# A change to a kernel

A Trainium2 kernel in Tile for eight cores. Each change is traced through the code before it is run; then its result is given, and at the end why.

## The inputs

From the reference program:

~~~python
kernel_name = 'mk_metaformer_d1_conv_nchw384_r4_bbacc4'
~~~

The reference program's inputs, by name, type and shape, before any split over the cores:

~~~text
x: bfloat16 [4, 96, 56, 56]
L0_conv_xl: bfloat16 [1]
L0_conv_qkv_w: bfloat16 [288, 96]
L0_conv_proj_w: bfloat16 [96, 96]
L0_conv_proj_b: bfloat16 [96]
L0_ffn_gate_w: bfloat16 [96, 4]
L0_ffn_gate_b: bfloat16 [4]
L0_ffn_w1: bfloat16 [4, 96, 384]
L0_ffn_b1: bfloat16 [4, 384]
L0_ffn_w2: bfloat16 [4, 384, 96]
L0_ffn_b2: bfloat16 [4, 96]
~~~

## The kernel

This version passes the check below.

~~~python
import numpy as np
import ml_dtypes
import concourse.bass as bass
import concourse.tile as tile
from concourse import mybir
from concourse.libnrt import PhysicalAddress, ArmIdentity
from concourse.replica_groups import get_dma_mask_from_physical
F32 = mybir.dt.float32
BF16 = mybir.dt.bfloat16
ALU = mybir.AluOpType
ACT = mybir.ActivationFunctionType
AX = mybir.AxisListType
C = 96
NT = 16
P = 128
NW = 49
WARM = (6, 1, 8, 2, 6, 4, 0, 1, 5, 0, 4, 3, 1, 2, 1, 0, (0, 0, 0), 0)
def input_shard_spec():
    return {"x": (("core_a", "core_b"), None, "hbm", None)}
def window0(i):
    return min(2 * (i % 4), 5)
def _consts():
    cols = {}
    parts = []
    off = 0
    def add(name, a):
        nonlocal off
        full = np.zeros((128, a.shape[1]), np.float32)
        full[: a.shape[0]] = a
        cols[name] = (off, off + a.shape[1], a.shape[0])
        off += a.shape[1]
        parts.append(full)
    add("c96", 96.0 * np.eye(96) - 1.0)
    add("ident", np.eye(128))
    add("ones", np.ones((128, 1)))
    cols["early"] = (0, off, 128)
    hd = np.arange(96) // 12
    add("hm", (hd[:, None] == np.arange(8)[None, :]).astype(np.float32))
    add("dg", (np.arange(52)[:, None] // 4 == np.arange(13)[None, :]).astype(np.float32))
    p = np.arange(P)
    mask, p7, vm = [], [], []
    for i in range(NT):
        w = 2 * (i % 4) + p // 64
        ok = (w < 7) & ((i < 12) | (p % 64 < 32))
        k = window0(i) + np.arange(12) % 4
        w = np.minimum(w, 6)[:, None]
        mask.append(np.where((k >= w) & (k <= w + 2), 0.0, -1e30))
        vm.append(ok[:, None].astype(np.float32))
        p7.append((ok[:, None] & (w == np.arange(7))) / 64.0)
    add("p7", np.concatenate(p7, 1))
    add("vm", np.concatenate(vm, 1))
    add("mask", np.concatenate(mask, 1))
    g = np.zeros((6, 9))
    g[1:6, 1:8] = 1
    add("ing", g.reshape(1, 54))
    return np.concatenate(parts, 1).astype(ml_dtypes.bfloat16), cols
def kernel(tc, ins, outs):
    nc = tc.nc
    out = outs[0]
    arr, cols = _consts()
    NCC = arr.shape[1]
    ctab = nc.inline_tensor(arr, name="consttab")
    x_d = ins["x"][0].rearrange("c h w -> c (h w)")
    by_logical = {ArmIdentity(q, n=128).logical: ArmIdentity(q, n=128).pa for q in range(128)}
    with tc.sbuf_pool(name="sb", bufs=1) as sb, tc.psum_pool(name="ps", bufs=1) as ps, (
        tc.manual_schedule(
            engines={
                mybir.EngineType.PE, mybir.EngineType.Activation, mybir.EngineType.DVE,
                mybir.EngineType.Pool,
            }
        )
    ):
        nc.scalar.preload_act_table_set("natural_log_exp_and_others")
        def bank(b, name, shape, dt=F32):
            return ps.tile(shape, dt, name=name, offset=2048 * b)
        def opened(recv):
            cm = tc.collective(
                replica_groups=[list(range(8))], shared_outs=[recv], sems=1,
                alternate_barrier_sems=True,
            )
            return cm, cm.__enter__()
        def swap(block, recv, pairs):
            cm, col = block
            (sem,) = col.sems
            for arm in tc.SwitchCoreId([mybir.EngineType.Pool], n=128):
                rank = arm.logical % 8
                peer = by_logical[arm.logical - rank + (rank ^ 1)]
                for to, of in pairs:
                    col.remote_dma(
                        to, of, remote_sem=sem, pid=peer.pnc, routing_id=peer.rid,
                        dma_engine_mask=get_dma_mask_from_physical(
                            arm.pa.phys, peer.phys
                        ),
                    )
                n = bin(get_dma_mask_from_physical(peer.phys, arm.pa.phys)).count("1")
                col.wait_inc(sem, n * len(pairs), acquire=[recv])
            cm.__exit__(None, None, None)
        sfr = sb.tile([C, 2, 7], F32, name="sfr")
        first_swap = opened(sfr[:])
        wz = sb.tile([128, 512], BF16, name="wz")
        nc.vector.memset(wz[:], 0.0)
        def warm(n, cols=512, b=7):
            w = bank(b, "warm", [128, 512])
            for _ in range(n):
                nc.tensor.matmul(
                    w[:, 0:cols], wz[:, 0:128], wz[:, 0:cols], start=True, stop=True
                )
        warm(6)
        XN = sb.tile([C, 1568], BF16, name="XN")
        cst = sb.tile([128, NCC], BF16, name="cst")
        ne = cols["early"][1]
        nc.sync.dma_start(out=XN[:, 0:784], in_=x_d[:, 0:784])
        nc.scalar.dma_start(out=XN[:, 784:], in_=x_d[:, 784:])
        nc.sync.dma_start(out=cst[:, :ne], in_=ctab[:, 0:ne])
        nc.scalar.dma_start(out=cst[:, ne:], in_=ctab[:, ne:])
        def cc(name, rows=None):
            a, b, r = cols[name]
            return cst[: (rows or r), a:b]
        qkvw = sb.tile([C, 3, C], BF16, name="qkvw")
        qv = ins["L0_conv_qkv_w"].rearrange("(h s d) c -> s h d c", s=3, d=12)
        pw = sb.tile([C, C], BF16, name="pw")
        gwt = sb.tile([C, 4], BF16, name="gwt")
        pbt = sb.tile([C, 1], BF16, name="pbt")
        gbt = sb.tile([128, 4], BF16, name="gbt")
        nc.sync.dma_start(out=gwt[:], in_=ins["L0_ffn_gate_w"][:, :])
        for s in range(3):
            nc.sync.dma_start(out=qkvw[:, s, :], in_=qv[s])
        nc.sync.dma_start(out=pw[:], in_=ins["L0_conv_proj_w"][:, :])
        nc.sync.dma_start(out=pbt[:], in_=ins["L0_conv_proj_b"].rearrange("(c o) -> c o", o=1))
        nc.sync.dma_start(
            out=gbt[:],
            in_=ins["L0_ffn_gate_b"].rearrange("(o e) -> o e", o=1).broadcast_to([128, 4]),
        )
        W1 = sb.tile([C + 1, 4, 384], BF16, name="W1")
        nc.sync.dma_start(out=W1[0:C], in_=ins["L0_ffn_w1"].rearrange("e d h -> d e h"))
        nc.sync.dma_start(
            out=W1[C : C + 1], in_=ins["L0_ffn_b1"].rearrange("(o e) h -> o e h", o=1)
        )
        W2 = sb.tile([128, 4, 3, C], BF16, name="W2")
        for e in range(4):
            nc.sync.dma_start(
                out=W2[:, e], in_=ins["L0_ffn_w2"][e].rearrange("(k p) d -> p k d", p=128)
            )
        B2 = sb.tile([65, C], BF16, name="B2")
        nc.gpsimd.memset(B2[:], 0.0)
        nc.sync.dma_start(
            out=B2[:52], in_=ins["L0_ffn_b2"][:, :].unsqueeze(0).broadcast_to([13, 4, C])
        )
        pid_sp = nc.sync.partition_id()
        pid_dve = nc.vector.partition_id()
        half = pid_dve % 2
        other = (pid_dve + 1) % 2
        def const(name, v):
            t = sb.tile([128, 1], F32, name=name)
            nc.vector.memset(t[:], v)
            return t
        eps1 = const("eps1", 1e-6)
        eps2 = const("eps2", 1e-5)
        sfp = sb.tile([C, 6, 9], BF16, name="sfp")
        nc.vector.memset(sfp[:], 0.0)
        XO = sb.tile([C, 1664], BF16, name="XO")
        AT = sb.tile([65, 1664], BF16, name="AT")
        sq2 = sb.tile([C, 1664], BF16, name="sq2")
        TT = sb.tile([C + 1, 1568], BF16, name="TT")
        nc.vector.memset(AT[:], 0.0)
        nc.gpsimd.memset(XO[:, 1568:], 0.0)
        xcs = sb.tile([P, NT, 128], BF16, name="xcs")
        xn = sb.tile([P, NT, 128], BF16, name="xn")
        sq1 = sb.tile([C, 2048], BF16, name="sq1")
        XT = sb.tile([C, 2048], BF16, name="XT")
        for t in (XT, sq1):
            nc.gpsimd.memset(
                t[:, 0:1536].rearrange("c (q y) -> c q y", y=512)[:, :, 448:512], 0.0
            )
            nc.gpsimd.memset(t[:, 1536:], 0.0)
        nc.gpsimd.memset(xcs[:, :, 96:128], 0.0)
        nc.gpsimd.memset(xn[:, :, 96:128], 0.0)
        ones = sb.tile([P, 128], BF16, name="ones")
        nc.gpsimd.memset(ones[:], 1.0)
        Sown = sb.tile([C, 7, 2, 7], F32, name="Sown")
        nc.gpsimd.memset(Sown[:], 0.0)
        Srec = sb.tile([C, 7, 2, 7], F32, name="Srec")
        nc.gpsimd.memset(Srec[:, 0:2], 0.0)
        igt = sb.tile([C, 105], BF16, name="igt")
        nc.gpsimd.memset(igt[:, 104:105], 1.0)
        Ad = sb.tile([P, 4 * 234], BF16, name="Ad")
        nc.gpsimd.memset(Ad[:], 0.0)
        nc.gpsimd.tensor_copy(igt[:, 0:96], cc("ident")[:C, :C])
        Wvm = sb.tile([C, 8, C], BF16, name="Wvm")
        nc.gpsimd.tensor_tensor(
            Wvm[:],
            qkvw[:, 2, :].unsqueeze(1).broadcast_to([C, 8, C]),
            cc("hm").unsqueeze(2).broadcast_to([C, 8, C]),
            ALU.mult,
        )
        qm = sb.tile([C, 9, 36], BF16, name="qm")
        aT = sb.tile([NW, 8, 6, 9], BF16, name="aT")
        po = sb.tile([65, 105], BF16, name="po")
        poc = sb.tile([65, C], BF16, name="poc")
        MT = sb.tile([65, 128], BF16, name="MT")
        GR = ((0, 448), (448, 896), (896, 1344), (1344, 1568))
        offs = (half * 1120, half * 224 + 448, other * 672 + 224)
        last = (other * 1344 + half * 168, other * 1400)
        def windows(t, q):
            if q < 3:
                return t[:, 512 * q : 512 * q + 448]
            return t[:, 1536:1984].rearrange("c (w y) -> c w y", y=64)[:, :, 0:32]
        def by_window(ap):
            return ap.rearrange("c (r w k) -> c w r k", w=7, k=8)
        for q in range(3):
            nc.vector.tensor_copy(
                windows(XT, q).rearrange("c (w r k) -> c w r k", w=7, k=8),
                by_window(XN[:, bass.ds(offs[q], 448)]),
            )
        dst = windows(XT, 3).rearrange("c w (r k) -> c w r k", k=8)
        for r0, r1 in ((0, 1), (1, 4)):
            nc.vector.tensor_copy(
                dst[:, :, r0:r1], by_window(XN[:, bass.ds(last[r0], 56 * (r1 - r0))])
            )
        rs = sb.tile([P, NT], F32, name="rs")
        lnv = sb.tile([P, NT], F32, name="lnv")
        prs = sb.tile([P, NT, 7], BF16, name="prs")
        pss = bank(5, "pss", [128, NT])
        def tiles(q):
            return range(4 * q, 4 * q + 4)
        def ssum(q):
            for i in tiles(q):
                nc.tensor.matmul(
                    pss[:, i : i + 1], sq1[:, i * P : i * P + P], cc("ones")[:C, :],
                    start=True, stop=True,
                )
        def chan(q):
            a, b = GR[q]
            pxc = bank(q % 3, "pxc", [C, 512])[:, 0 : b - a]
            if q == 3:
                pxc = pxc.rearrange("c (w y) -> c w y", w=7)
            nc.tensor.matmul(pxc, cc("c96", C), windows(XT, q), start=True, stop=True)
            nc.scalar.activation(windows(sq1, q), pxc, ACT.Square, scale=1.0 / 96.0)
        def toks(q):
            n = len(tiles(q))
            pxt = bank((3, 4, 6, 3)[q], "pxt", [128, 512])[:, 0 : 96 * n].rearrange(
                "p (t c) -> p t c", c=96
            )
            for t, i in enumerate(tiles(q)):
                nc.tensor.matmul(
                    pxt[:, t, :], XT[:, i * P : i * P + P], cc("c96", C),
                    start=True, stop=True,
                )
            dst = xcs[:, 4 * q : 4 * q + n, 0:96]
            if q == 2:
                nc.scalar.activation(dst, pxt, ACT.Copy, scale=1.0 / 96.0)
            else:
                nc.vector.tensor_scalar(dst, pxt, 1.0 / 96.0, None, ALU.mult)
        chan(0)
        chan(1)
        toks(0)
        chan(2)
        ssum(0)
        toks(1)
        chan(3)
        ssum(1)
        toks(2)
        toks(3)
        ssum(2)
        ssum(3)
        pgc = bank(1, "pgc", [C, 4])
        nc.tensor.matmul(pgc[:], cc("c96", C), gwt[:], start=True, stop=True)
        psw = bank(2, "psw", [C, 2, C])
        for s in range(2):
            nc.tensor.matmul(
                psw[:, s, :], qkvw[:, s, :], cc("ident")[:C, :C], start=True, stop=True
            )
        nc.scalar.activation(lnv[:], pss[:P], ACT.Ln, bias=eps1[:P], scale=1.0 / 96.0)
        nc.scalar.activation(rs[:], lnv[:], ACT.Exp, scale=-0.5)
        nc.scalar.copy(igt[:, 96:100], pgc[:])
        warm(WARM[0], 256)
        nc.vector.tensor_tensor(
            prs[:],
            cc("p7").rearrange("p (t k) -> p t k", k=7),
            rs[:].unsqueeze(2).broadcast_to([P, NT, 7]),
            ALU.mult,
        )
        nc.gpsimd.tensor_tensor(
            xn[:, 8:16, 0:96], xcs[:, 8:16, 0:96],
            rs[:, 8:16].unsqueeze(2).broadcast_to([P, 8, 96]), ALU.mult,
        )
        def normalize(t0, t1):
            for i in range(t0, t1):
                nc.scalar.activation(
                    xn[:, i, 0:96], xcs[:, i, 0:96], ACT.Copy, scale=rs[:, i : i + 1]
                )
        normalize(0, 3)
        psf = [bank((6, 0)[j], "psf", [128, 14]) for j in range(2)]
        for j, qs in enumerate(((3, 2), (1, 0))):
            for q in qs:
                for i in tiles(q):
                    nc.tensor.matmul(
                        psf[j][:, 7 * (q % 2) : 7 * (q % 2) + 7], xcs[:, i, :], prs[:, i, :],
                        start=(i in (12, 4)), stop=True, skip_group_check=True,
                    )
        sfs = sb.tile([C, 2, 7], F32, name="sfs")
        nc.vector.tensor_copy(sfs[:], psf[0][:C].rearrange("c (a b) -> c a b", b=7))
        swap(first_swap, sfr[:], [(sfr[:], sfs[:])])
        nc.scalar.copy(sfp[:, 1:3, 1:8], psf[1][:C].rearrange("c (a b) -> c a b", b=7))
        nc.vector.tensor_copy(sfp[:, 3, 1:8], sfs[:, 0, :])
        second_swap = opened(Srec[:, 2:7])
        normalize(3, 8)
        for t in (qm, aT, po, poc, MT):
            nc.gpsimd.memset(t[:], 0.0)
        nc.gpsimd.memset(sq2[:, 1568:], 0.0)
        nc.gpsimd.memset(TT[C : C + 1, :], 1.0)
        nc.vector.tensor_tensor(igt[:, 100:104], pgc[:], igt[:, 96:100], ALU.subtract)
        rss = sb.tile([P, NT], F32, name="rss")
        nc.vector.tensor_scalar(rss[:], rs[:], float(C) ** -0.5, None, ALU.mult)
        WV = sb.tile([C, 8, 105], BF16, name="WV")
        warm(WARM[1], 256)
        NE = 105
        E = sb.tile([P, NT, 12], F32, name="E")
        sm = sb.tile([P, NT], F32, name="sm")
        rsum = sb.tile([P, NT], F32, name="rsum")
        mx = sb.tile([P, NT], F32, name="mx")
        d = sb.tile([P, NT, 12], F32, name="d")
        HG = ((0, 8), (8, 16))
        def masks(g):
            t0, t1 = HG[g]
            pl = bank(3 + g, "pl", [128, 512])[:, 0 : 12 * (t1 - t0)]
            nc.tensor.matmul(
                pl, cc("ident")[:P, :], cc("mask")[:, 12 * t0 : 12 * t1],
                start=True, stop=True, skip_group_check=True,
            )
            return pl
        def logits(g, pl):
            t0, t1 = HG[g]
            pl3 = pl.rearrange("p (t k) -> p t k", k=12)
            for i in range(t0, t1):
                q = i // 4
                nc.tensor.matmul(
                    pl3[:, i - t0, :],
                    XT[:, i * P : i * P + P],
                    sfp[:, q : q + 3, window0(i) : window0(i) + 4],
                    start=False, stop=True, skip_group_check=True,
                )
            return pl3[:P]
        pl1 = masks(1)
        pl0 = logits(0, masks(0))
        psp = bank(0, "psp", [C, NE])
        nc.tensor.matmul(psp[:], pw[:], igt[:], start=True, stop=True)
        psb = bank(1, "psb", [1, NE])
        nc.tensor.matmul(psb[:], pbt[:], igt[:], start=True, stop=True)
        g0, g1 = (slice(a, b) for a, b in HG)
        nc.vector.tensor_reduce(mx[:, g0], pl0, AX.X, ALU.max)
        nc.vector.tensor_tensor(sfp[:, 4, 1:8], sfs[:, 1, :], sfr[:, 1, :], ALU.add)
        nc.vector.tensor_copy(sfp[:, 5, 1:8], sfr[:, 0, :])
        warm(WARM[9], 256)
        pl1 = logits(1, pl1)
        def b12(a):
            return a.unsqueeze(2).broadcast_to([P, a.shape[1], 12])
        def shift(gs, pl3):
            nc.vector.tensor_tensor(d[:, gs, :], pl3, b12(mx[:, gs]), ALU.subtract)
        def scale(gs):
            nc.vector.tensor_tensor(d[:, gs, :], d[:, gs, :], b12(rss[:, gs]), ALU.mult)
            nc.scalar.activation(E[:, gs, :], d[:, gs, :], ACT.Exp)
        band = Ad[:].rearrange("p (q y) -> p q y", y=234)[:, :, 0:224].rearrange(
            "p q (t k) -> p q t k", k=56
        )[:, :, :, 0:27].rearrange("p q t (r c) -> p q t r c", c=9)[:, :, :, :, 0:4]
        def norm_rows(q0, q1):
            for q in range(q0, q1):
                g = slice(4 * q, 4 * q + 4)
                nc.vector.tensor_tensor(
                    band[:, q],
                    E[:, g, :].rearrange("p t (r c) -> p t r c", c=4),
                    rsum[:, g].unsqueeze(2).unsqueeze(3).broadcast_to([P, 4, 3, 4]),
                    ALU.mult,
                )
        pSA = bank(5, "pSA", [128, 2, 64])
        def sums(t0, t1):
            for v in range(2):
                for i in range(t0, t1):
                    q, t = i // 4, i % 4
                    st = window0(i)
                    one = (
                        ones[:] if q < 3 and t < 3
                        else cc("vm")[:, i : i + 1].broadcast_to([P, 128])
                    )
                    nc.tensor.matmul(
                        pSA[:, v, 9 * q : 9 * q + 27].rearrange("p (r c) -> p r c", c=9)[
                            :, :, st : st + 4
                        ],
                        xn[:, i, :] if v == 0 else one,
                        band[:, q, t],
                        start=(i == 0 and v == 0), stop=True, skip_group_check=True,
                    )
        shift(g0, pl0)
        scale(g0)
        nc.vector.tensor_reduce(mx[:, g1], pl1, AX.X, ALU.max)
        wT = sb.tile([C, 2, C], BF16, name="wT")
        nc.scalar.copy(wT[:], psw[:])
        pT = sb.tile([C, NE], BF16, name="pT")
        nc.scalar.copy(pT[:], psp[:])
        pbe = sb.tile([1, NE], BF16, name="pbe")
        nc.scalar.copy(pbe[:], psb[:])
        warm(WARM[2], 256)
        pwvs = []
        for g in range(2):
            pwv = bank((2, 0)[g], "pwv", [C, 4, NE])
            for h in range(4):
                nc.tensor.matmul(
                    pwv[:, h, :], Wvm[:, 4 * g + h, :], pT[:], start=True, stop=True
                )
            pwvs.append(pwv)
        warm(WARM[15], 256)
        shift(g1, pl1)
        nc.vector.tensor_reduce(sm[:, g0], E[:, g0, :], AX.X, ALU.add)
        scale(g1)
        nc.vector.reciprocal(rsum[:, g0], sm[:, g0])
        norm_rows(0, 2)
        sums(0, 8)
        nc.vector.tensor_reduce(sm[:, g1], E[:, g1, :], AX.X, ALU.add)
        nc.vector.reciprocal(rsum[:, g1], sm[:, g1])
        warm(WARM[14], 256)
        for q in (2, 3):
            norm_rows(q, q + 1)
            sums(4 * q, 4 * q + 4)
        for g in range(2):
            nc.scalar.copy(WV[:, 4 * g : 4 * g + 4, :], pwvs[g][:])
        inner = (
            pSA[:C, :, 0:54].rearrange("c v (a b) -> c a v b", b=9)[:, 1:6, :, 1:8]
        )
        Ssend = sb.tile([C, 5, 2, 7], F32, name="Ssend")
        nc.vector.tensor_copy(Ssend[:, ::-1], inner)
        def place_xo(k0, k1):
            parts = GR[:3] + ((1344, 1400), (1400, 1568))
            for (a, b), off in zip(parts[k0:k1], (offs + last)[k0:k1]):
                nc.vector.tensor_copy(XO[:, a:b], XN[:, bass.ds(off, b - a)])
        place_xo(0, 3)
        swap(second_swap, Srec[:, 2:7], [(Srec[:, 2:7], Ssend[:])])
        nc.scalar.copy(Sown[:, 0:5, 0, :], inner[:, :, 0, :])
        nc.scalar.activation(Sown[:, 0:5, 1, :], inner[:, :, 1, :], ACT.Copy, bias=1e-12)
        B2blk = sb.tile([65, 13, C], BF16, name="B2blk")
        nc.gpsimd.tensor_tensor(
            B2blk[:],
            B2[:].unsqueeze(1).broadcast_to([65, 13, C]),
            cc("dg", 65).unsqueeze(2).broadcast_to([65, 13, C]),
            ALU.mult,
        )
        for g in range(2):
            ptr = bank((6, 0)[g], "ptr", [54, 1024], BF16)
            for t in range(8):
                i = 8 * g + t
                lo = 225 * (i // 4) + 56 * (i % 4) - window0(i)
                nc.tensor.transpose(
                    ptr[:, t * P : t * P + P], Ad[:, lo : lo + 54], cc("ident")
                )
            for q in (2 * g, 2 * g + 1):
                rows = 4 if q == 3 else 8
                nc.scalar.copy(
                    by_window(AT[:54, GR[q][0] : GR[q][1]]),
                    ptr[:, 512 * (q % 2) : 512 * (q % 2) + 448].rearrange(
                        "k (w r c) -> k w r c", w=7, c=8
                    )[:, :, 0:rows, :],
                )
        warm(WARM[4], 256)
        St = sb.tile([C, 7, 2, 7], F32, name="St")
        nc.vector.tensor_tensor(St[:], Sown[:], Srec[:], ALU.add)
        ra = sb.tile([C, 7, 7], F32, name="ra")
        nc.vector.reciprocal(ra[:], St[:, :, 1, :])
        sft = sb.tile([C, 7, 7], BF16, name="sft")
        nc.vector.tensor_tensor(sft[:], St[:, :, 0, :], ra[:], ALU.mult)
        sfl = sft[:].rearrange("c a b -> c (a b)")
        pq = bank(1, "pq", [C, 35])
        pk = bank(2, "pk", [C, NW])
        nc.tensor.matmul(pq[:], wT[:, 0, :], sfl[:, 0:35], start=True, stop=True)
        nc.tensor.matmul(pk[:], wT[:, 1, :], sfl, start=True, stop=True)
        HGR = ((0, 3), (3, 6), (6, 8))
        for h0, h1 in HGR:
            nc.vector.scalar_tensor_tensor(
                qm[:, h0:h1, 0:35],
                pq[:].unsqueeze(1).broadcast_to([C, h1 - h0, 35]),
                12.0 ** -0.5,
                cc("hm")[:, h0:h1].unsqueeze(2).broadcast_to([C, h1 - h0, 35]),
                ALU.mult, ALU.mult,
            )
        kb = sb.tile([C, NW], BF16, name="kb")
        nc.scalar.copy(kb[:], pk[:])
        VP8 = sb.tile([NW, 8, NE], BF16, name="VP8")
        def values(g):
            pvp = bank((3, 4)[g], "pvp", [NW, 4, NE])
            nc.tensor.matmul(
                pvp[:].rearrange("n h o -> n (h o)"), sfl,
                WV[:, 4 * g : 4 * g + 4, :].rearrange("c h o -> c (h o)"),
                start=True, stop=True,
            )
            return pvp
        G = 108
        pvps = [values(0)]
        plg = []
        for i in range(3):
            plg.append(bank((5, 7, 1)[i], f"plg{i}", [G, NW]))
            nc.tensor.matmul(
                plg[i][:], qm[:, 3 * i : 3 * i + 3, :].rearrange("c a b -> c (a b)"), kb[:],
                start=True, stop=True, skip_group_check=True,
            )
        pvps.append(values(1))
        warm(WARM[17], 256, 6)
        NTK = 13
        LCH = (
            (0, 512), (512, 1024), (1024, 1536), (1536, 1568), (1024, 1152), (1152, 1536)
        )
        CH = ((0, 512), (512, 896), (896, 1144), (1144, 1400), (1400, 1568))
        TL = [(128 * t, 128) for t in range(8)] + [
            (1024, 120), (1144, 128), (1272, 128), (1400, 84), (1484, 84)
        ]
        CT = ((0, 4), (4, 7), (7, 9), (9, 11), (11, 13))
        L = [bank(k, f"L{k}", [C, 512]) for k in range(3)]
        sx = bank(6, "sx", [128, 512])
        pg = sx[:, 0:117].rearrange("p (t g) -> p t g", g=9)
        pxd = sx[:C, 128:160]
        pxs = [L[0][:], L[1][:], L[2][:], pxd]
        def rewarm(n):
            for _ in range(n):
                nc.tensor.matmul(
                    sx[:, 256:512], wz[:, 0:128], wz[:, 0:256], start=False, stop=True,
                    skip_group_check=True,
                )
        def spread_heads(i):
            n = (3, 3, 2)[i]
            src = pats[i][:].rearrange("n (h m) -> n h m", m=36)[:, 0:n, 0:35].rearrange(
                "n h (a b) -> n h a b", b=7
            )
            eng = nc.vector.tensor_copy if i < 2 else nc.scalar.copy
            eng(aT[:, 3 * i : 3 * i + n, 1:6, 1:8], src)
        place_xo(3, 5)
        amx = sb.tile([G, 3], F32, name="amx")
        ae = sb.tile([G, 3, NW], F32, name="ae")
        asm = sb.tile([G, 3], F32, name="asm")
        at = sb.tile([G, 3, NW], BF16, name="at")
        pats = []
        for i in range(3):
            nc.vector.tensor_reduce(amx[:, i : i + 1], plg[i][:], AX.X, ALU.max, negate=True)
            nc.scalar.activation(
                ae[:, i, :], plg[i][:], ACT.Exp, bias=amx[:, i : i + 1],
                accum_out=asm[:, i : i + 1],
            )
        for g in range(2):
            nc.scalar.copy(VP8[:, 4 * g : 4 * g + 4, :], pvps[g][:])
        rewarm(WARM[5])
        def residual(k):
            a, b = LCH[k]
            nc.tensor.matmul(pxs[k], cc("c96", C), XO[:, a:b], start=True, stop=False)
        for i in range(3):
            nc.vector.reciprocal(asm[:, i : i + 1], asm[:, i : i + 1])
            nc.vector.tensor_scalar(
                at[:, i, :], ae[:, i, :], asm[:, i : i + 1], None, ALU.mult
            )
        for i in range(3):
            pats.append(bank((5, 7, 3)[i], "pat", [NW, G], BF16))
            nc.tensor.transpose(pats[i][:], at[:, i, :], cc("ident")[:G, :G])
            rewarm(WARM[16][i])
            if i == 1:
                residual(0)
        for i in range(3):
            spread_heads(i)
        ppo = bank(4, "ppo", [54, NE])
        nc.tensor.matmul(ppo[:], cc("ing"), pbe[:], start=True, stop=False)
        for h in range(8):
            nc.tensor.matmul(
                ppo[:], aT[:, h].rearrange("n a b -> n (a b)"), VP8[:, h, :],
                start=False, stop=(h == 7),
            )
        residual(2)
        residual(1)
        rewarm(WARM[7])
        nc.vector.tensor_scalar(
            poc[:54], ppo[:, 0:96], 96.0, ppo[:, 104:105], ALU.mult, ALU.subtract
        )
        nc.scalar.copy(po[:54], ppo[:])
        H = [sb.tile([128, 3, 512], BF16, name=f"h{j}") for j in range(3)]
        bigs = {}
        def bigat(i):
            return i % 2 if i < 17 else (2, 1, 0)[i - 17]
        def hidden(i, k, e):
            a, b = CH[k]
            if i == 0:
                parts = [
                    bank(0, "big", [128, 512]), bank(1, "big", [128, 2, 512])
                ]
                bigs[0] = big = parts
            elif k < 2:
                bigs[i] = big = bank(3 * (i % 2), "big", [128, 3, 512])
            else:
                bigs[i] = big = bank(2 * bigat(i), "bigs", [128, 4, 256])[:, 0:3]
            for j in range(3):
                dst = big[:, j, 0 : b - a] if i else (
                    parts[0][:] if j == 0 else parts[1][:, j - 1, :]
                )
                nc.tensor.matmul(
                    dst, W1[:, e, j * 128 : (j + 1) * 128], TT[:, a:b],
                    start=True, stop=True,
                )
        def first_half(i, k, e):
            n = CH[k][1] - CH[k][0]
            if i not in bigs:
                hidden(i, k, e)
            h = H[i % 3]
            if i == 0:
                nc.scalar.activation(h[:, 1:, :], bigs[0][1][:], ACT.Gelu)
            else:
                nc.scalar.activation(h[:, :, 0:n], bigs[i][:, :, 0:n], ACT.Gelu)
            return h
        for k in (0, 1, 2):
            a, b = LCH[k]
            nc.tensor.matmul(pxs[k], poc[:], AT[:, a:b], start=False, stop=True)
        x2c = sb.tile([C, 1568], BF16, name="x2c")
        def center(k):
            a, b = LCH[k]
            nc.vector.tensor_scalar(x2c[:, a:b], pxs[k], 1.0 / 96.0, None, ALU.mult)
        ln2 = sb.tile([128, NTK], F32, name="ln2")
        rsb = sb.tile([128, NTK], BF16, name="rsb")
        rsn = sb.tile([128, NTK], F32, name="rsn")
        px5 = bank(5, "px5", [128, 512])
        pssa = bank(7, "pssa", [128, 4])
        pssb = px5[:, 0:9]
        def square(k):
            a, b = LCH[k]
            nc.scalar.activation(sq2[:, a:b], pxs[k], ACT.Square, scale=1.0 / 96.0)
        def var(t0, t1, dst):
            for t in range(t0, t1):
                a = TL[t][0]
                nc.tensor.matmul(
                    dst[:, t - t0 : t - t0 + 1], sq2[:, a : a + 128], cc("ones")[:C, :],
                    start=True, stop=True,
                )
        def rln(t0, t1, src):
            nc.scalar.activation(
                ln2[:, t0:t1], src, ACT.Ln, bias=eps2[:], scale=1.0 / 96.0
            )
        def rexp(t0, t1):
            nc.scalar.activation(rsb[:, t0:t1], ln2[:, t0:t1], ACT.Exp, scale=-0.5)
        def spread(k):
            la, lb = LCH[k]
            for t, (a, n) in enumerate(TL):
                lo, hi = max(a, la), min(a + n, lb)
                if lo < hi:
                    nc.tensor.matmul(
                        prb[k][:, lo - la : hi - la],
                        rsb[:, t : t + 1].broadcast_to([128, C]),
                        cc("ident")[:, lo - a : hi - a], start=True, stop=True,
                    )
        def t4(name):
            return sb.tile([128, NTK, 4], F32, name=name)
        def b14(a):
            return a.unsqueeze(2).broadcast_to([128, NTK, 4])
        def norm(k):
            a, b = LCH[k]
            nc.vector.tensor_tensor(TT[0:C, a:b], prb[k][:, : b - a], x2c[:, a:b], ALU.mult)
        square(0)
        center(1)
        for t, (a, n) in enumerate(TL):
            nc.tensor.matmul(
                pg[:, t, :], XO[:, a : a + 128], igt[:, 96:105],
                start=(t == 0), stop=True, skip_group_check=True,
            )
        nc.tensor.matmul(
            pxd, cc("c96", C), XO[:, 1536:1568], start=False, stop=True,
            skip_group_check=True,
        )
        var(0, 4, pssa)
        nc.tensor.matmul(
            pxd, poc[:], AT[:, 1536:1568], start=False, stop=True, skip_group_check=True
        )
        for t, (a, n) in enumerate(TL):
            nc.tensor.matmul(
                pg[:, t, :], AT[:, a : a + 128], po[:, 96:105],
                start=False, stop=True, skip_group_check=True,
            )
        square(2)
        nc.vector.tensor_tensor(sq2[:, 512:1024], x2c[:, 512:1024], x2c[:, 512:1024], ALU.mult)
        rln(0, 4, pssa[:])
        square(3)
        rexp(0, 4)
        center(0)
        nc.scalar.activation(x2c[:, 1024:1536], pxs[2], ACT.Copy, scale=1.0 / 96.0)
        warm(WARM[10], 256, 3)
        prb = {k: bank((3, 7)[k], f"prb{k}", [C, 512]) for k in range(2)}
        prb[3] = px5[:C, 64:96]
        prb[4] = px5[:C, 128:256]
        var(4, 13, pssb)
        spread(0)
        rln(4, 13, pssb)
        nc.scalar.activation(rsn[:], ln2[:], ACT.Exp, scale=-0.5)
        nc.gpsimd.tensor_copy(rsb[:, 4:13], rsn[:, 4:13])
        nc.scalar.preload_act_table_set("gelu_and_others")
        g0 = t4("g0")
        nc.vector.tensor_copy(g0[:], pg[:, :, 0:4])
        mean = sb.tile([128, NTK], F32, name="mean")
        nc.vector.tensor_scalar(mean[:], pg[:, :, 8], 1.0 / 96.0, None, ALU.mult)
        norm(0)
        g1 = t4("g1")
        nc.vector.tensor_tensor(g1[:], pg[:, :, 4:8], g0[:], ALU.add)
        center(3)
        warm(WARM[8], 256, 4)
        spread(3)
        spread(4)
        hidden(0, 0, 0)
        spread(1)
        warm(WARM[12], 256, 6)
        hidden(1, 0, 1)
        warm(WARM[13], 256, 6)
        nc.vector.scalar_tensor_tensor(
            g1[:], g1[:], 1.0 / 96.0, b14(rsn[:]), ALU.mult, ALU.mult
        )
        norm(3)
        nc.vector.tensor_tensor(
            g1[:], g1[:], gbt[:].unsqueeze(1).broadcast_to([128, NTK, 4]), ALU.add
        )
        norm(4)
        gm = sb.tile([128, NTK], F32, name="gm")
        nc.vector.tensor_reduce(gm[:], g1[:], AX.X, ALU.max)
        nc.vector.tensor_tensor(g1[:], g1[:], b14(gm[:]), ALU.subtract)
        th = t4("th")
        nc.scalar.activation(H[0][:, 0, :], bigs[0][0][:], ACT.Gelu)
        nc.scalar.activation(th[:], g1[:], ACT.Tanh, scale=0.5)
        g2 = t4("g2")
        gm2 = sb.tile([128, NTK], F32, name="gm2")
        nc.vector.tensor_scalar(g2[:], g1[:], 0.0, -1e30, ALU.is_ge, ALU.mult)
        nc.vector.tensor_tensor(g2[:], g2[:], g1[:], ALU.add)
        rd = t4("rd")
        nc.vector.tensor_scalar(rd[:], th[:], -1.0, 1.0, ALU.mult, ALU.add)
        nc.vector.tensor_reduce(gm2[:], g2[:], AX.X, ALU.max)
        nc.vector.reciprocal(rd[:], rd[:])
        g3 = t4("g3")
        nc.vector.tensor_tensor(g3[:], g1[:], b14(gm2[:]), ALU.is_ge)
        ge = t4("ge")
        nc.vector.scalar_tensor_tensor(ge[:], th[:], 1.0, rd[:], ALU.add, ALU.mult)
        gz = sb.tile([128, NTK], F32, name="gz")
        nc.vector.tensor_reduce(gz[:], ge[:], AX.X, ALU.add)
        nc.vector.tensor_tensor(g2[:], g3[:], ge[:], ALU.mult)
        gs2 = sb.tile([128, NTK], F32, name="gs2")
        nc.vector.tensor_reduce(gs2[:], g2[:], AX.X, ALU.add)
        nc.vector.scalar_tensor_tensor(gs2[:], gz[:], 1e-9, gs2[:], ALU.mult, ALU.add)
        nc.vector.reciprocal(gs2[:], gs2[:])
        M = t4("M")
        nc.vector.tensor_tensor(M[:], g2[:], b14(gs2[:]), ALU.mult)
        Mb = sb.tile([128, NTK, 4], BF16, name="Mb")
        norm(1)
        nc.vector.tensor_copy(Mb[:], M[:])
        L0 = [sb.tile([C, 4, b - a], BF16, name=f"land{g}") for g, (a, b) in enumerate(CH[:4])]
        L1 = [sb.tile([C, 4, 448], BF16, name=f"back{g}") for g in range(3)]
        LM = sb.tile([C, 4, 392], BF16, name="middle")
        def staged(k):
            return L0[k][:, 0, :] if k < 4 else LM[:, 0, 0:168]
        pieces = (
            ((0, 448, 0, 0), (448, 512, 1, 0)),
            ((0, 384, 1, 64),),
            ((0, 248, 2, 0),),
            ((0, 200, 2, 248), (200, 256, 3, 336)),
            ((0, 84, 3, 168), (84, 168, 3, 252)),
        )
        small = [1]
        def sbank(name, shape, dt=F32):
            small[0] ^= 1
            return bank(6 + small[0], name, shape, dt)
        def gate_bias():
            pmt = bank(7, "pmt", [52, 128], BF16)
            nc.tensor.transpose(pmt[:], Mb[:].rearrange("p t e -> p (t e)"), cc("ident"))
            nc.vector.tensor_copy(MT[:52], pmt[:])
        acc = {}
        def products(k, e, h, b=None):
            py = sbank("py", [128, 4, C]) if b is None else bank(b, "py", [128, 4, C])
            t0, t1 = CT[k]
            for t in range(t0, t1):
                c0 = TL[t][0] - CH[k][0]
                for j in range(3):
                    nc.tensor.matmul(
                        py[:, t - t0, :], h[:, j, c0 : c0 + 128], W2[:, e, j, :],
                        start=(j == 0), stop=(j == 2),
                    )
            return py
        def accumulate(k, e, py, last):
            if e == 0:
                acc[k] = (
                    sb.tile([128, 4, C], F32, name="acc", tag="acc", bufs=2),
                    sb.tile([128, 4, C], BF16, name="accb", tag="accb", bufs=2),
                )
            ac, acb = acc[k]
            t0, t1 = CT[k]
            for t in range(t0, t1):
                m = TL[t][1]
                u = t - t0
                gcol = M[:m, t, e : e + 1]
                prev = mean[:m, t : t + 1].broadcast_to([m, C]) if e == 0 else ac[:m, u, :]
                nc.vector.scalar_tensor_tensor(
                    (acb if last else ac)[:m, u, :], py[:m, u, :], gcol, prev,
                    ALU.mult, ALU.add,
                )
        def second_half(k, e, h, b=None):
            accumulate(k, e, products(k, e, h, b), e == 3)
        def back(pf, k, part, us=None):
            a = CH[k][0]
            t0, t1 = CT[k]
            for t in range(t0, t1):
                if us is not None and t - t0 not in us:
                    continue
                m = TL[t][1]
                c0 = TL[t][0] - a
                nc.tensor.matmul(
                    pf[:, c0 : c0 + m], part[:m, t - t0, :], cc("ident")[:m, :m],
                    start=False, stop=True, skip_group_check=True,
                )
        def biases(k, b=None):
            a = CH[k][0]
            pf = sbank("pf", [C, 512]) if b is None else bank(b, "pf", [C, 512])
            t0, t1 = CT[k]
            for t in range(t0, t1):
                m = TL[t][1]
                c0 = TL[t][0] - a
                nc.tensor.matmul(
                    pf[:, c0 : c0 + m], B2blk[:, t, :], MT[:, :m],
                    start=(t == t0), stop=True, skip_group_check=True,
                )
            return pf
        def emit(pf, k):
            a, b = CH[k]
            nc.vector.tensor_tensor(staged(k), pf[:, : b - a], x2c[:, a:b], ALU.add)
        def finish(k, b=None):
            pf = biases(k, b)
            back(pf, k, acc[k][1])
            emit(pf, k)
        steps = [(k, e) for k in range(5) for e in range(4)]
        hs = {}
        for i in range(16):
            hs[i] = first_half(i, *steps[i])
            if i == 4:
                py = products(0, 2, hs[2])
                gate_bias()
                accumulate(0, 2, py, False)
            elif i >= 2:
                second_half(*steps[i - 2], hs[i - 2])
            if i >= 3 and steps[i - 3][1] == 3:
                k = steps[i - 3][0]
                finish(k, (None, 4, 5)[k])
            if i == 9:
                prb[5] = bank(5, "prb2", [C, 512])
                spread(5)
                norm(5)
        hs[16] = first_half(16, 4, 0)
        second_half(3, 2, hs[14])
        hs[17] = first_half(17, 4, 1)
        second_half(3, 3, hs[15])
        hs[18] = first_half(18, 4, 2)
        second_half(4, 0, hs[16])
        hs[19] = first_half(19, 4, 3)
        finish(3, 4)
        pfs = []
        for u, t in enumerate(range(*CT[4])):
            pfs.append(bank((5, 3)[u], "pf", [C, 512]))
            nc.tensor.matmul(
                pfs[u][:, : TL[t][1]], B2blk[:, t, :], MT[:, : TL[t][1]],
                start=True, stop=True, skip_group_check=True,
            )
        accumulate(4, 1, products(4, 1, hs[17]), True)
        yb = sb.tile([128, 2, 2, C], BF16, name="yb")
        t0 = CT[4][0]
        ms = [TL[t][1] for t in range(*CT[4])]
        py = products(4, 2, hs[18])
        pyl = []
        for u, t in enumerate(range(*CT[4])):
            pyl.append(bank((0, 2)[u], "pyl", [128, C]))
            c0 = TL[t][0] - CH[4][0]
            for j in range(3):
                nc.tensor.matmul(
                    pyl[u][:], hs[19][:, j, c0 : c0 + 128], W2[:, 3, j, :],
                    start=(j == 0), stop=(j == 2),
                )
        def scaled(u, e, src):
            m = ms[u]
            nc.scalar.activation(
                yb[:m, e - 2, u, :], src[:m], ACT.Copy, scale=M[:m, t0 + u, e : e + 1]
            )
        scaled(0, 2, py[:, 0, :])
        scaled(0, 3, pyl[0])
        scaled(1, 2, py[:, 1, :])
        m = ms[1]
        nc.vector.tensor_scalar(
            yb[:m, 1, 1, :], pyl[1][:m], M[:m, t0 + 1, 3:4], None, ALU.mult
        )
        for u in range(2):
            t = t0 + u
            lo, m = TL[t]
            for part in (acc[4][1], yb[:, 0], yb[:, 1]):
                nc.tensor.matmul(
                    pfs[u][:, :m], part[:m, u, :], cc("ident")[:m, :m],
                    start=False, stop=True, skip_group_check=True,
                )
            c0 = lo - CH[4][0]
            nc.vector.tensor_tensor(
                staged(4)[:, c0 : c0 + m], pfs[u][:, :m], x2c[:, lo : lo + m], ALU.add
            )
        places = [t[:, 1:4] for t in L0] + [t[:] for t in L1]
        places += [LM[:, 0, 168:392], LM[:, 1:4, :]]
        def place(d, img, lo, n):
            t = L1[d] if d < 3 else LM
            return t[:, img, lo : lo + n]
        arrived = []
        for k in range(5):
            got = [L0[k][:, 1:4]] if k < 4 else [LM[:, 0, 168:336], LM[:, 1:4, 0:336]]
            if k < 4:
                for n0, n1, d, lo in pieces[k]:
                    t = L1[d] if d < 3 else LM
                    got.append(t[:, :, lo : lo + n1 - n0])
            arrived.append(got)
        with tc.collective(
            replica_groups=[list(range(8))], shared_outs=places, sems=5
        ) as col:
            sems = col.sems
            for arm in tc.SwitchCoreId([mybir.EngineType.Pool], n=128):
                rank = arm.logical % 8
                first = arm.logical - rank
                dst = by_logical[first]
                img = rank // 2
                if rank == 0:
                    col.wait_entry_barrier(synchronizes=places)
                for k in range(5):
                    if rank == 0:
                        tot = sum(
                            bin(get_dma_mask_from_physical(
                                by_logical[first + q].phys, dst.phys)).count("1")
                            * (len(pieces[k]) if q % 2 or k == 4 else 1)
                            for q in range(1, 8)
                        )
                        col.wait_inc(sems[k], tot, acquire=arrived[k])
                        continue
                    mask = get_dma_mask_from_physical(arm.pa.phys, dst.phys)
                    if rank % 2:
                        moves = [
                            (place(d, img, lo, n1 - n0), staged(k)[:, n0:n1])
                            for n0, n1, d, lo in pieces[k]
                        ]
                    elif k < 4:
                        moves = [(L0[k][:, img, :], staged(k))]
                    else:
                        moves = [
                            (LM[:, img, n0:n1], staged(k)[:, n0:n1])
                            for n0, n1, _, _ in pieces[k]
                        ]
                    for to, of in moves:
                        col.remote_dma(
                            to, of, remote_sem=sems[k], pid=dst.pnc, routing_id=dst.rid,
                            dma_engine_mask=mask,
                        )
            o = out.rearrange("i c h w -> c i (h w)")
            def store(d, src):
                nc.sync.dma_start(
                    out=o[:, :, d : d + src.shape[2]], in_=src, cond=(pid_sp == 0)
                )
            store(0, L0[0][:])
            store(2688, L1[0][:])
            store(512, L0[1][:])
            store(2240, L1[1][:])
            store(896, L0[2][:])
            store(1792, L1[2][:, :, 0:192])
            store(1144, L0[3][:])
            store(1984, L1[2][:, :, 192:448])
            store(1400, LM[:])
~~~

## The check

Each version is built for the chip and then run in the instruction-level simulator with its race detector on. The run must end, and the outputs must be finite and agree with the reference within bounds. A version can fail by a data race, a semaphore race, a deadlock, NaN or inf, wrong values, a read of memory that it has not written, or a refusal by the build. The simulator fills memory that was never written with NaN and refuses most reads of bytes that still belong to an earlier tile. Tile gives a tile its slot at its first write; tiles of one tag take their slots in the order in which the code first writes them, while other ready work may be reordered; a deadlock over slots is found when the kernel is built.

## Change 1, to the kernel above

~~~diff
--- before.py
+++ after.py
@@ -14,7 +14,7 @@
 NT = 16
 P = 128
 NW = 49
-WARM = (6, 1, 8, 2, 6, 4, 0, 1, 5, 0, 4, 3, 1, 2, 1, 0, (0, 0, 0), 0)
+WARM = (6, 1, 8, 2, 6, 2, 0, 1, 5, 0, 2, 3, 1, 2, 1, 0, (0, 0, 0), 0)
 def input_shard_spec():
     return {"x": (("core_a", "core_b"), None, "hbm", None)}
 def window0(i):
@@ -529,10 +529,10 @@
             )
             eng = nc.vector.tensor_copy if i < 2 else nc.scalar.copy
             eng(aT[:, 3 * i : 3 * i + n, 1:6, 1:8], src)
-        place_xo(3, 5)
         amx = sb.tile([G, 3], F32, name="amx")
         ae = sb.tile([G, 3, NW], F32, name="ae")
         asm = sb.tile([G, 3], F32, name="asm")
+        nc.scalar.copy(VP8[:, 0:4, :], pvps[0][:])
         at = sb.tile([G, 3, NW], BF16, name="at")
         pats = []
         for i in range(3):
@@ -541,12 +541,12 @@
                 ae[:, i, :], plg[i][:], ACT.Exp, bias=amx[:, i : i + 1],
                 accum_out=asm[:, i : i + 1],
             )
-        for g in range(2):
-            nc.scalar.copy(VP8[:, 4 * g : 4 * g + 4, :], pvps[g][:])
-        rewarm(WARM[5])
+        nc.scalar.copy(VP8[:, 4:8, :], pvps[1][:])
         def residual(k):
             a, b = LCH[k]
             nc.tensor.matmul(pxs[k], cc("c96", C), XO[:, a:b], start=True, stop=False)
+        rewarm(WARM[5])
+        residual(2)
         for i in range(3):
             nc.vector.reciprocal(asm[:, i : i + 1], asm[:, i : i + 1])
             nc.vector.tensor_scalar(
@@ -560,6 +560,7 @@
                 residual(0)
         for i in range(3):
             spread_heads(i)
+        place_xo(3, 5)
         ppo = bank(4, "ppo", [54, NE])
         nc.tensor.matmul(ppo[:], cc("ing"), pbe[:], start=True, stop=False)
         for h in range(8):
@@ -567,7 +568,6 @@
                 ppo[:], aT[:, h].rearrange("n a b -> n (a b)"), VP8[:, h, :],
                 start=False, stop=(h == 7),
             )
-        residual(2)
         residual(1)
         rewarm(WARM[7])
         nc.vector.tensor_scalar(
~~~

### Trace

1. The hunks, in order.
- `WARM`: index 5 goes from 4 to 2 and index 10 from 4 to 2. These are the counts of `rewarm(WARM[5])` (bank 6, columns 256:512) and `warm(WARM[10], 256, 3)` (bank 3).
- `place_xo(3, 5)` is removed ahead of `amx`. It is a DVE copy of `XN` into `XO`.
- The `VP8[:, 0:4, :]` copy from `pvps[0]` (bank 3) moves ahead of the three Exp activations on ScalarE. The `VP8[:, 4:8, :]` copy from `pvps[1]` (bank 4) stays after them.
- `rewarm(WARM[5])` now follows the definition of `residual`, and `residual(2)` is added after it (TensorE, bank 2).
- `place_xo(3, 5)` returns after the `spread_heads` loop.
- The old `residual(2)`, after the `ppo` group, is removed. `residual(1)` stays.

2. Warm counts. Does any consumer depend on them? `rewarm` writes `sx[:, 256:512]` with `start=False`. The readers of `sx` take `pg` at columns 0:117 and `pxd` at 128:160, so columns 256:512 are never read. The later `start=(t == 0)` on `pg` clears the bits of the bank. `warm` in bank 3 makes a tile that nothing reads, between `pat` number 2 and `prb0`. Two matmuls still serve `WARM[10]`, so the access pattern is unchanged. Closed.

3. Split `VP8` copies. Is `pvps[0]` written before the moved copy? `pvps = [values(0)]` comes earlier, and it fills `pvp[:]` as `[49, 4, 105]`, 420 fp32 columns, or 1680 bytes, in bank 3. The copy has the same operands as the old g=0 trip, and ScalarE may read PSUM. The second copy covers 4:8. Together they write all eight heads before `VP8[:, h, :]` is read for `ppo`. Bank 3 goes to `pats[2]` and bank 4 to `ppo`, and both come later in the code than the copies that drain them. Closed by `nc.scalar.copy(VP8[:, 4:8, :], pvps[1][:])`.

4. Bank 2 for the early `residual(2)`. Does `L[2]` still collide with `pk`? `pk` is in bank 2 and its only reader is `nc.scalar.copy(kb[:], pk[:])`. That copy precedes the `plg` matmuls, which read `kb`. `pwvs[0]`, also in bank 2, was drained into `WV` before that. So the bank is free in code order, and TensorE's wait points back to earlier ScalarE work. No cycle arises. `residual(0)` (bank 0) and `residual(1)` (bank 1, after `plg[2]` is consumed) are unaffected.

5. The `XO` operand of `residual(2)`. `LCH[2]` is `(1024, 1536)`, so the matmul is `cc("c96", C)` against `XO[:, 1024:1536]`. Who writes those columns beforehand?
- `nc.gpsimd.memset(XO[:, 1568:], 0.0)` writes 1568:1664.
- `place_xo(0, 3)` takes `parts[0:3]`, that is `GR[:3]`: (0,448), (448,896), (896,1344).
- `place_xo(3, 5)` takes (1344,1400) and (1400,1568).

Before the change the last call stood ahead of `residual(2)`. Now it stands after the `spread_heads` loop, below the new call. So columns 1344:1536, 192 bf16 columns on 96 partitions, have no writer before the read.

6. Could the later copy still arrive first? Tile derives dependences from access history in trace order. The matmul sees no earlier write of 1344:1536, so it waits only for the writes of 1024:1344. The later `place_xo` becomes a write after this read and is held behind it. The schedule is also manual for PE and DVE. `place_xo(3, 5)` further follows `spread_heads`, which needs `pats`, whose transposes TensorE issues after `residual(2)`. Every schedule therefore reads the columns unwritten.

7. Could those bytes hold something harmless? `XO` is its own named tile in a `bufs=1` pool and there is no whole-tile memset of it. The simulator fills unwritten memory with NaN. The result is not overwritten either: the `poc` matmul into `pxs[2]` uses `start=False`, and `square(2)` and the `x2c[:, 1024:1536]` activation then read it. NaN would reach the output as a consequence, after the bad read itself.

8. The remaining `XO` readers. `residual(0)` reads 0:512 and `residual(1)` reads 512:1024, both written by `place_xo(0, 3)`. The `pg` matmuls and `pxd` (1536:1568) come after the relocated copy. These close.

9. Weighing. The `VP8` split, the bank reuse and the warm counts hold. The one fault is certain on every schedule: `residual(2)` reads `XO[:, 1344:1536]` before `place_xo(3, 5)` writes it. The forecast is a failure on a read of never-written memory. NaN in `pxs[2]` is its follow-on and the second choice of label.

Verdict before the run: it reads memory that it has not written, or goes out of bounds (chance of passing: 3 in 100).

### Result

The version read memory that it had not written, or went out of bounds.

~~~text
concourse.bass_interp.WorkerFailure: Worker process crashed during simulation: 1 (exit code 1), 2 (exit code 1), 3 (exit code 1), 4 (exit code 1), 5 (exit code 1), 6 (exit code 1)
Worker 1 raised RuntimeError: Attempt to read data for sbuf tensor XO_156 (id: 21) accessed memory that's partially uninitialized
(The other workers' errors are in this exception's `raised`, and on stderr.)
~~~

## Trying a fix

Step 5 found it: the uninitialized read of `XO_156` is `residual(2)` on `XO[:, 1344:1536]`. Both parts of `place_xo(3, 5)` must come first. Placed after the `amx` reductions, they still leave DVE's head, and `residual(2)` stays early.

~~~diff
--- before.py
+++ after.py
@@ -546,4 +546,5 @@
             a, b = LCH[k]
             nc.tensor.matmul(pxs[k], cc("c96", C), XO[:, a:b], start=True, stop=False)
+        place_xo(3, 5)
         rewarm(WARM[5])
         residual(2)
@@ -561,5 +562,4 @@
         for i in range(3):
             spread_heads(i)
-        place_xo(3, 5)
         ppo = bank(4, "ppo", [54, NE])
         nc.tensor.matmul(ppo[:], cc("ing"), pbe[:], start=True, stop=False)
~~~

With `place_xo(3, 5)` traced first, `residual(2)` waits for the writes of 1344:1568, and every `XO` column it reads has a writer. The copies read only `XN`, so DVE waits for nothing from `residual(2)` and no cycle arises. What remains is a second fault hidden by the crash, in the early use of bank 2 or the split `VP8` copies; `pk` is drained by `kb` and both halves precede `ppo`, so that risk is small. Chance of passing: 94 in 100.

The patched version passed the check.

The run confirms that every `XO` column read by `residual(2)` is now written first; the patched version was not run on a chip. The added order is the order the data needs, so the patch cures the fault. It gives up the place of `place_xo(3, 5)` below `spread_heads`: the copies again precede the reciprocals on DVE. `residual(2)` could instead move below the late copies, ahead of `ppo`. No run tested the `VP8` split or the `WARM` counts alone.

## Why change 1 failed

The rule is in the check and the code: a matmul's read of an operand needs an earlier write of its bytes, and from access history Tile orders that read behind a write of those bytes only if the write is traced before it. In the passing kernel `place_xo(3, 5)` stood before `amx`, ahead of every `residual`. A chip would be harmed too (not run): the product of stale SBUF would enter `pxs[2]`, and the later `poc` matmul would add to it.

The trace in hindsight. Step 5 decided it, and step 6 holds: the later copy is kept behind the read. The 192 columns recount as 1536 − 1344, and the 1680 bytes of `pvp` as 4 × 105 × 4. The failing run settles the doubt of step 7: the read itself is refused. The patched version passes with the early `residual(2)` in bank 2, the `VP8` split and the new `WARM` counts in place, which agrees with steps 2 to 4.

To carry over. When a copy that fills part of a tile is moved later and a matmul on that tile is moved earlier, compare the matmul's column range with the ranges written above its new place.
